# A change to a kernel

A Trainium2 kernel in raw Bass for eight cores. Each change is traced through the code before it is run; then its result is given, and at the end why.

## The inputs

From the reference program:

~~~python
kernel_name = 'mk_prb_d1_jaxref_1024_5dbbf7'
~~~

The reference program's inputs, by name, type and shape, before any split over the cores:

~~~text
L0_attn_x: float32 [32, 2048, 1024]
L0_attn_w_in: float32 [3072, 1024]
L0_attn_w_out: float32 [1024, 1024]
L0_ffn_weight_q: int8 [1024, 1024]
L0_ffn_weight_scale: float32 [1024]
L0_ffn_bias: float32 [1024]
~~~

## The kernel

This version passes the check below.

~~~python
import numpy as np
import ml_dtypes
import concourse.bass as bass
import concourse.mybir as mybir
from concourse.bass_utils import run_bass_kernel_spmd
from contextlib import ExitStack
F32 = mybir.dt.float32
BF16 = mybir.dt.bfloat16
I8 = mybir.dt.int8
U32 = mybir.dt.uint32
ALU = mybir.AluOpType
AF = mybir.ActivationFunctionType
AX = mybir.AxisListType.X
BF = ml_dtypes.bfloat16
H = 16
E = 1024
TOK = 512
NCORES = 8
SEQ = 2048
SLOPES = [2.0 ** (-(h + 1) * 8.0 / H) for h in range(H)]
MAGIC = 12582912.0
SCALE = 0.125
NE = 7
CENTER = 32.0
NPB = 5
PAIR2 = 3
NXR = 3
ENGS = ("sync", "tensor", "vector", "scalar", "gpsimd")
SEM_OF = {"tensor": "T", "vector": "V", "scalar": "S", "gpsimd": "G"}
TILES = [4, 0, 1, 2, 3]
STEPS = 5
SLOTS = 8
PER_BLOCK = STEPS * SLOTS
PLAN = [
    [("V", 0, 1), ("V", 0, 2), ("V", 0, 3), ("K", 2, 0), ("Q", 2, 0)],
    [("V", 1, 0), ("F", 0, 0), ("P", 0, 0), ("K", 3, 0), ("Q", 3, 0)],
    [("V", 1, 1), ("F", 0, 1), ("P", 0, 1), ("K", 4, 0), ("Q", 4, 0)],
    [("V", 1, 2), ("F", 1, 0), ("P", 1, 0), ("K", 5, 0), ("Q", 5, 0)],
    [("V", 1, 3), ("F", 1, 1), ("P", 1, 1), ("K", 6, 0), ("Q", 6, 0)],
    [("F", 2, 0), ("F", 2, 1), ("P", 2, 0), ("K", 7, 0), ("Q", 7, 0)],
    [("P", 2, 1), ("F", 3, 0), ("P", 3, 0), ("F", 3, 1), ("P", 3, 1)],
    [("K+", 0, 0), ("Q+", 0, 0), ("K+", 1, 0), ("Q+", 1, 0), ("V+", 0, 0)],
]
XN_LOAD = {(0, 0): 0, (1, 0): 1, (2, 0): 2, (3, 0): 3}
XN_STAT = {(1, 1): 0, (2, 1): 1, (3, 1): 2, (4, 1): 3}
XN_NORM = {(1, 2): 0, (2, 2): 1, (3, 2): 2, (4, 2): 3}
XN_AMAX = {(1, 4): 0, (2, 4): 1, (3, 4): 2, (4, 4): 3}
XN_TURN = {(6, 0): 0, (6, 1): 1, (6, 2): 2, (6, 3): 3}
XN_TURN_DMA = (5, 4)
XN_SCALES = (5, 0)
XR_LOAD_OWN = {(5, 0): 0, (7, 0): 1, (7, 3): 2}
XQ_MAKE_OWN = {(7, 1): 0}
XQ_TURN_OWN = {(7, 3): 0}
XR_LOAD = {(3, 0): 3}
XQ_MAKE = {(0, 2): 1, (1, 3): 2, (3, 2): 3}
XB_MAKE = {(0, 1): 0, (2, 3): 1, (4, 3): 2, (5, 2): 3}
XQ_TURN = {(0, 4): 1, (2, 3): 2, (4, 3): 3}
FROWS_AT = (2, 0)
LAST_SLOT = [("FO", 0, 0), ("FO", 0, 1), ("FO", 1, 0), ("FO", 1, 1), ("FO", 2, 0)]
END_PLAN = {(0, 0): ("F", 2, 1), (0, 2): ("F", 3, 0), (0, 3): ("F", 3, 1), (0, 4): ("P", 0, 0),
            (1, 0): ("P", 0, 1), (1, 1): ("P", 1, 0), (1, 2): ("P", 1, 1), (1, 3): ("P", 2, 0),
            (1, 4): ("P", 2, 1), (2, 0): ("P", 3, 0), (2, 1): ("P", 3, 1)}
LAST_LOAD = {(0, 1): 0, (0, 2): 1, (5, 0): 2, (6, 3): 3}
LAST_MAKE = {(4, 4): 0, (5, 3): 1, (6, 4): 2, (7, 2): 3}
LAST_TURN = {(5, 2): 0, (6, 3): 1, (7, 2): 2, (7, 4): 3}
LAST_BIAS = {(5, 2): 0, (6, 1): 1, (7, 1): 2}
END_BIAS = (0, 0)
FIRST_STAT = {(1, 0): 0, (1, 1): 1, (1, 2): 2, (1, 3): 3}
FIRST_AMAX = {(2, 0): 0, (2, 1): 1, (2, 2): 2, (2, 3): 3}
def _split3(x):
    out = []
    rest = np.asarray(x, np.float64)
    for _ in range(3):
        part = rest.astype(np.float32).astype(BF)
        out.append(part)
        rest = rest - part.astype(np.float64)
    return out
def _host_constants():
    c = {}
    c["ident"] = np.eye(128, dtype=BF)
    jj = np.arange(128)[None, :]
    pp = np.arange(128)[:, None]
    tri = np.zeros((128, 256), BF)
    tri[:, 0:128] = np.where(jj > pp, 0.0, 1.0).astype(BF)
    tri[:, 128:256] = np.where(jj < pp, 0.0, 1.0).astype(BF)
    c["tri"] = tri
    pos = np.arange(512, dtype=np.float64)
    er = np.zeros((2, NE, 2, PAIR2, 512), BF)
    for h in range(2 * PAIR2):
        s8 = 8.0 * SLOPES[h]
        keys = _split3(-s8 * (pos + CENTER + 256.0))
        for slot in range(2):
            sign = 1.0 if slot == 0 else -1.0
            off = _split3(np.full(512, sign * s8 * 256.0))
            rows = [np.full(512, s8).astype(BF)] + keys + off
            for r in range(NE):
                er[h % 2, r, slot, h // 2] = rows[r]
    c["erows"] = er.reshape(2, NE, 2 * PAIR2 * 512)
    kb = np.zeros((128, H - 2 * PAIR2, 8), np.float32)
    for h in range(2 * PAIR2, H):
        for chunk in range(8):
            kb[:, h - 2 * PAIR2, chunk] = SLOPES[h] * (256.0 - 128 * chunk - np.arange(128))
    c["kbias"] = kb.reshape(128, (H - 2 * PAIR2) * 8)
    one = np.ones(512, BF)
    q = pos.astype(np.float32).astype(BF)
    fr = np.zeros((3, NE, 2, 512), BF)
    for v, (qrow, sign) in enumerate([(np.zeros(512, BF), 1.0), (q, -1.0), (q, 1.0)]):
        rows = [qrow] + [one] * 3 + [(one * BF(sign)).astype(BF)] * 3
        for r in range(NE):
            fr[v, r, :] = rows[r][None, :]
    c["frows"] = fr.reshape(3, NE, 1024)
    return c
class Prog:
    def __init__(self, sem_names):
        self.ops = {e: [] for e in ENGS}
        self.cnt = {s: 0 for s in sem_names}
    def op(self, eng, fn, waits=(), inc=True):
        sem = SEM_OF[eng] if inc else None
        self.ops[eng].append((fn, list(waits), sem, 1))
        if sem is None:
            return None
        self.cnt[sem] += 1
        return (sem, self.cnt[sem])
    def dma(self, eng, dst, src, sem, waits=()):
        self.ops[eng].append((lambda e, d=dst, s=src: e.dma_start(out=d, in_=s), list(waits), sem, 16))
        self.cnt[sem] += 16
        return (sem, self.cnt[sem])
    def turn(self, dst, src, sem, waits=()):
        self.ops["sync"].append((lambda e, d=dst, s=src: e.dma_start_transpose(d, s), list(waits), sem, 16))
        self.cnt[sem] += 16
        return (sem, self.cnt[sem])
    def emit(self, block, sems):
        for eng_name in ENGS:
            ops_list = self.ops[eng_name]
            deco = {"sync": block.sync, "tensor": block.tensor, "vector": block.vector,
                    "scalar": block.scalar, "gpsimd": block.gpsimd}[eng_name]
            def body(eng, ops_list=ops_list):
                seen = {}
                for fn, waits, sem, amt in ops_list:
                    for (s, v) in waits:
                        if v > seen.get(s, 0):
                            eng.wait_ge(sems[s], v)
                            seen[s] = v
                    inst = fn(eng)
                    if sem is not None:
                        inst.then_inc(sems[sem], amt)
            deco(body)
def build_nc(n_seq=4, n_blk=4):
    nc = bass.Bass("TRN2", target_bir_lowering=False)
    NT = n_seq * n_blk
    def dram(name, shape, dt, kind="ExternalInput"):
        return nc.dram_tensor(name, shape, dt, kind=kind).ap()
    xh = dram("x", [NT * TOK, E], F32)
    outh = dram("out", [NT * TOK, E], F32, "ExternalOutput")
    w2h = dram("w2", [16, 128, 1024], F32)
    wvh = dram("wv", [2, 128, 4096], F32)
    wouth = dram("wout", [128, 8192], F32)
    wqh = dram("wq", [128, 8192], I8)
    wsbh = dram("wsb", [128, 1024], F32)
    biasbh = dram("biasb", [128, 1024], BF16)
    identh = dram("ident", [128, 128], BF16)
    trih = dram("tri", [128, 256], BF16)
    erowh = dram("erows", [2, NE, 2 * PAIR2 * 512], BF16)
    kbiash = dram("kbias", [128, (H - 2 * PAIR2) * 8], F32)
    frowh = dram("frows", [3, NE, 1024], BF16)
    w2bf = dram("w2bf", [16, 128, 1024], BF16, "Internal")
    with ExitStack() as ctx:
        def sb(name, shape, dt):
            return ctx.enter_context(nc.sbuf_tensor(name, shape, dt))
        wv_sb = sb("wv_sb", [128, 2 * 8 * 512], BF16)
        wout_sb = sb("wout_sb", [128, 8 * 1024], BF16)
        wq_sb = sb("wq_sb", [128, 8 * 1024], BF16)
        wqk = [sb(f"wqk{i}", [128, 1024], BF16) for i in range(4)]
        wsb_sb = sb("wsb_sb", [128, 1024], F32)
        biasb_sb = sb("biasb_sb", [128, 1024], BF16)
        ident_sb = sb("ident_sb", [128, 128], BF16)
        tri_sb = sb("tri_sb", [128, 256], BF16)
        xpre = [sb(f"xpre{i}", [128, 1024], F32) for i in range(2)]
        xn = [sb(f"xn{i}", [128, 1024], BF16) for i in range(4)]
        xres = [sb(f"xres{i}", [128, 1024], F32) for i in range(3)]
        xqt = sb("xqt", [128, 512], F32)
        xq = sb("xq", [128, 1024], BF16)
        xqfm = [sb(f"xqfm{i}", [128, 1024], BF16) for i in range(2)]
        xnfm = sb("xnfm", [128, 8 * 512], BF16)
        qa = sb("qa", [128, 4 * 512], BF16)
        qb = sb("qb", [128, 4 * 512], BF16)
        ka = sb("ka", [128, 2 * PAIR2 * 512], BF16)
        kb = sb("kb", [128, 2 * PAIR2 * 512], BF16)
        k2 = sb("k2", [128, 2 * (8 - PAIR2) * 512], BF16)
        q2 = sb("q2", [128, 2 * 512], BF16)
        kbias_sb = sb("kbias_sb", [128, (H - 2 * PAIR2) * 8], F32)
        vst = sb("vst", [128, 2 * 4 * 8 * 192], BF16)
        pbuf = [sb(f"p{i}", [128, 1024], BF16) for i in range(NPB)]
        ofm = [sb(f"ofm{i}", [128, 8 * 512], BF16) for i in range(2)]
        rbuf = sb("r", [128, 512], F32)
        ubuf = [sb(f"u{i}", [128, 512], F32) for i in range(4)]
        small = sb("small", [128, 122], F32)
        small_at = 0
        def cut(n, w):
            nonlocal small_at
            o = small_at
            small_at += n * w
            return [small[:, o + i * w:o + (i + 1) * w] for i in range(n)]
        stbn = cut(4, 12)
        mv = cut(4, 2)
        veps = cut(4, 1)
        negm = cut(3, 4)
        rstd = cut(3, 4)
        amx = cut(2, 4)
        xs = cut(3, 4)
        rxs = cut(1, 4)[0]
        alpha = cut(3, 4)
        mhalf = cut(1, 1)[0]
        def ps(name, cols):
            return ctx.enter_context(nc.psum_tensor(name, [128, cols], F32))
        sc = [ps(f"sc{i}", 1024) for i in range(2)]
        oa = ps("oa", 512)
        ob = ps("ob", 512)
        dn = [ps(f"dn{i}", 512) for i in range(2)]
        dma_sems = (["TN", "TQ0", "TQ1", "C", "CK", "CI", "CW", "CB", "XS2", "XS3", "WV0", "WV1", "WO", "WQ", "EA", "EB", "FA", "FB"]
                    + [f"W{i}" for i in range(4)] + [f"WG{i}" for i in range(4)] + [f"WS{i}" for i in range(4)]
                    + [f"XP{i}" for i in range(2)] + [f"XR{i}" for i in range(NXR)]
                    + [f"ST{i}" for i in range(8)])
        sem_names = ["T", "V", "S", "G"] + dma_sems
        sems = {s: ctx.enter_context(nc.semaphore(s)) for s in sem_names}
        P = Prog(sem_names)
        def kslot(h, slot, c0, w):
            t = ka if h % 2 == 0 else kb
            o = (slot * PAIR2 + h // 2) * 512 + c0
            return t[:, o:o + w]
        def k2slot(p, slot):
            o = (slot * (8 - PAIR2) + p - PAIR2) * 512
            return k2[:, o:o + 512]
        def q2tile(p):
            return q2[:, 512 * (p % 2):512 * (p % 2) + 512]
        def qtile(h, buf, c0, w):
            t = qa if h % 2 == 0 else qb
            return t[:, buf * 512 + c0:buf * 512 + c0 + w]
        def vlhs(h, slot, tc):
            o = ((slot * 4 + tc) * 8 + h // 2) * 192
            return vst[:, o:o + 128] if h % 2 == 0 else vst[:, o + 64:o + 192]
        def vdst(slot, tc, half):
            o = ((slot * 4 + tc) * 8 + half * 4) * 192
            v = vst[:, o:o + 768].rearrange("p (a c) -> p a c", a=4)
            first = v[:, :, 0:64]
            second = v[:, :, 128:192]
            return first, second
        def rows_of(t, tc):
            r = t * TOK + tc * 128
            return slice(r, r + 128)
        dn_free = [[], []]
        dn_next = 0
        sc_free = [[], []]
        o_free = []
        p_free = [[] for _ in range(NPB)]
        r_free = []
        u_free = [[] for _ in range(8)]
        wqk_free = [[] for _ in range(4)]
        wqk_ready = {}
        w2bf_done = {}
        k_done = {}
        q_done = {}
        v_done = {}
        k_seen = {}
        q_seen = {}
        v_seen = {}
        f_ready = {}
        ofm_done = {}
        ofm_free = [[], []]
        xnfm_ready = {}
        xnfm_free = []
        xpre_ready = {}
        xpre_free = [[], []]
        xn_ready = {}
        xn_free = [[] for _ in range(4)]
        xres_ready = {}
        xres_free = [[] for _ in range(NXR)]
        xb_ready = {}
        xq_ready = {}
        xq_free = []
        xqt_free = []
        xqfm_ready = {}
        xqfm_free = [[], []]
        stats = {}
        u_ready = {}
        sc_done = {}
        exp_done = {}
        mask_done = {}
        pv_plan = {}
        den_plan = {}
        norm_plan = {}
        after = []
        last_adds = []
        def xsrc(t, tc):
            return xpre[tc % 2] if t > 0 or tc < 2 else xres[tc - 2]
        ci_tok = P.dma("sync", ident_sb[:, :], identh, "CI")
        for tc in range(4):
            xpre_ready[(0, tc)] = P.dma("sync", xsrc(0, tc)[:, :], xh[rows_of(0, tc), :],
                                        f"XP{tc}" if tc < 2 else f"XS{tc}")
        z = []
        for t_, r0, r1 in [(ka, 64, 128), (kb, 0, 64)]:
            z.append(P.op("scalar", lambda e, a=t_, r0=r0, r1=r1: e.memzero(a[r0:r1, :])))
        for t_, r0, r1 in [(qa, 64, 128), (qb, 0, 64)]:
            z.append(P.op("scalar", lambda e, a=t_, r0=r0, r1=r1: e.memzero(a[r0:r1, :])))
        e_tok = [P.dma("sync", ka[64:64 + NE, :], erowh[0], "EA", waits=[z[0]]),
                 P.dma("sync", kb[0:NE, :], erowh[1], "EB", waits=[z[1]])]
        def load_frows(buf, variant, waits):
            a = P.dma("sync", qa[64:64 + NE, buf * 512:buf * 512 + 1024], frowh[variant], "FA", waits=waits)
            b = P.dma("sync", qb[0:NE, buf * 512:buf * 512 + 1024], frowh[variant], "FB")
            return [a, b]
        f_odd = load_frows(2, 2, [z[2], z[3]])
        f_even = load_frows(0, 0, f_odd)
        for buf in range(2):
            f_ready[buf] = f_even
            f_ready[2 + buf] = f_odd
        c_tok = P.dma("sync", tri_sb[:, :], trih, "C")
        kb_tok = P.dma("sync", kbias_sb[:, :], kbiash, "CK")
        late_c = {}
        def load_late_constants():
            late_c["wsb"] = P.dma("sync", wsb_sb[:, :], wsbh, "CW")
            late_c["biasb"] = P.dma("sync", biasb_sb[:, :], biasbh, "CB")
        QK = [(k, p) for p in range(8) for k in ("K", "Q")]
        def fc_of(seq):
            kind, p = QK[seq % 16]
            return 8 + p if kind == "K" else p
        def load_wqk(seq):
            if seq >= 16 * NT:
                return
            i = seq % 4
            if seq < 16:
                waits = wqk_free[i] + ([w2bf_done[seq - 4]] if seq >= 4 else [])
                wqk_ready[seq] = P.dma("gpsimd", wqk[i][:, :], w2h[fc_of(seq)], f"WG{i}", waits=waits)
                w2bf_done[seq] = P.dma("sync", w2bf[fc_of(seq)], wqk[i][:, :], f"WS{i}",
                                       waits=[wqk_ready[seq]])
            else:
                waits = list(wqk_free[i])
                if seq < 32:
                    waits += [w2bf_done[seq - 16], w2bf_done[12 + i]]
                wqk_ready[seq] = P.dma("sync", wqk[i][:, :], w2bf[fc_of(seq)], f"W{i}", waits=waits)
        g_half = P.op("gpsimd", lambda e: e.memset(mhalf[:, :], -0.5))
        for seq in range(4):
            i = seq
            wqk_ready[seq] = P.dma("gpsimd", wqk[i][:, :], w2h[fc_of(seq)], f"WG{i}")
        wv_tok = []
        ones_tok = []
        late_w = {}
        def load_wv0():
            wv_tok.append(P.dma("gpsimd", wv_sb[:, 0:4096], wvh[0], "WV0"))
        def set_ones():
            vones = vst[:, :].rearrange("p (a c) -> p a c", c=192)[:, :, 64:128]
            ones_tok.append(P.op("gpsimd", lambda e: e.memset(vones, 1.0)))
        def load_late_weights():
            wv_tok.append(P.dma("gpsimd", wv_sb[:, 4096:8192], wvh[1], "WV1"))
        def load_late_weights2():
            late_w["wq"] = P.dma("gpsimd", wq_sb[:, :], wqh, "WQ")
            late_w["wout"] = P.dma("gpsimd", wout_sb[:, :], wouth, "WO")
        for seq in range(4):
            w2bf_done[seq] = P.dma("sync", w2bf[fc_of(seq)], wqk[seq][:, :], f"WS{seq}",
                                   waits=[wqk_ready[seq]])
        def xn_load(t, tc):
            if (t, tc) not in xpre_ready:
                i = tc % 2
                xpre_ready[(t, tc)] = P.dma("sync", xpre[i][:, :], xh[rows_of(t, tc), :], f"XP{i}",
                                            waits=xpre_free[i])
        def xn_stat(t, tc):
            i, g = tc % 4, t % 3
            x = xsrc(t, tc)
            P.op("vector", lambda e: e.bn_stats(out=stbn[i][:, 0:6], in_=x[:, 0:512]),
                 waits=[xpre_ready[(t, tc)]], inc=False)
            v = P.op("vector", lambda e: e.bn_stats(out=stbn[i][:, 6:12], in_=x[:, 512:1024]))
            v = P.op("vector", lambda e: e.bn_aggr(out=mv[i][:, :], in_=stbn[i][:, :]), waits=[v])
            n = P.op("gpsimd", lambda e: e.tensor_scalar(
                out=negm[g][:, tc:tc + 1], in0=mv[i][:, 0:1], scalar1=-1.0, scalar2=0.0,
                op0=ALU.mult, op1=ALU.add), waits=[v])
            d = P.op("gpsimd", lambda e: e.tensor_scalar(
                out=x[:, :], in0=x[:, :], scalar1=negm[g][:, tc:tc + 1], scalar2=1.0,
                op0=ALU.add, op1=ALU.mult), waits=[n])
            stats[("d", t, tc)] = d
            ve = P.op("gpsimd", lambda e: e.tensor_scalar(
                out=veps[i][:, :], in0=mv[i][:, 1:2], scalar1=1e-5, scalar2=1.0,
                op0=ALU.add, op1=ALU.mult))
            stats[("rstd", t, tc)] = P.op("gpsimd", lambda e: e.tensor_tensor(
                out=rstd[g][:, tc:tc + 1], in0=veps[i][:, :], in1=mhalf[:, :], op=ALU.pow),
                waits=[ve, g_half])
        def xn_norm(t, tc):
            i, g = tc % 4, t % 3
            x = xsrc(t, tc)
            tok = P.op("gpsimd", lambda e: e.tensor_scalar(
                out=xn[tc][:, :], in0=x[:, :], scalar1=rstd[g][:, tc:tc + 1], scalar2=1.0,
                op0=ALU.mult, op1=ALU.mult),
                waits=[stats[("rstd", t, tc)], stats[("d", t, tc)]] + xn_free[tc])
            xn_ready[(t, tc)] = tok
        def xn_amax(t, tc):
            i, g = tc % 4, t % 3
            x = xsrc(t, tc)
            tok = P.op("vector", lambda e: e.tensor_reduce(
                out=amx[t % 2][:, tc:tc + 1], in_=x[:, :], axis=AX, op=ALU.max,
                apply_absolute_value=True), waits=[stats[("d", t, tc)]])
            if t == 0 and tc >= 2:
                xres_free[tc - 2][:] = [tok, xn_ready[(t, tc)]]
            else:
                xpre_free[tc % 2][:] = [tok, xn_ready[(t, tc)]]
            stats[("amx", t, tc)] = tok
        def xn_scales(t):
            g = t % 3
            v = P.op("vector", lambda e: e.tensor_tensor(
                out=rxs[:, :], in0=amx[t % 2][:, :], in1=rstd[g][:, :], op=ALU.mult),
                waits=[stats[("rstd", t, 3)], stats[("amx", t, 3)]])
            v = P.op("vector", lambda e: e.tensor_scalar(
                out=xs[g][:, :], in0=rxs[:, :], scalar1=1e-6, scalar2=1.0 / 127.0,
                op0=ALU.max, op1=ALU.mult), waits=[v])
            v = P.op("vector", lambda e: e.reciprocal(out=rxs[:, :], in_=xs[g][:, :]), waits=[v])
            v = P.op("vector", lambda e: e.tensor_tensor(
                out=alpha[g][:, :], in0=rxs[:, :], in1=rstd[g][:, :], op=ALU.mult), waits=[v])
            stats[("alpha", t)] = v
        def turn(src, ready):
            nonlocal dn_next
            b = dn_next % 2
            dn_next += 1
            bank = dn[b][:, :].bitcast(BF16)
            tok = None
            for ec in range(8):
                tok = P.op("tensor", lambda e, ec=ec: e.transpose(
                    bank[:, 128 * ec:128 * (ec + 1)], src[:, 128 * ec:128 * (ec + 1)], ident_sb[:, :]),
                    waits=(ready + [ci_tok] + dn_free[b]) if ec == 0 else (), inc=(ec == 7))
            return b, bank, tok
        def xn_turn_dma(t):
            for tc in range(4):
                dst = xnfm[:, :].rearrange("p (a b) -> p a b", b=512)[:, :, 128 * tc:128 * (tc + 1)]
                tok = P.turn(dst, xn[tc][:, :], "TN", [xn_ready[(t, tc)]] + xnfm_free)
            for tc in range(4):
                xn_free[tc] = [tok]
            xnfm_ready[t] = tok
        def xn_turn(t, tc):
            b, bank, tok = turn(xn[tc], [xn_ready[(t, tc)]])
            xn_free[tc] = [tok]
            def evac():
                dst = xnfm[:, :].rearrange("p (a b) -> p a b", b=512)[:, :, 128 * tc:128 * (tc + 1)]
                s = P.op("scalar", lambda e: e.copy(out=dst, in_=bank.rearrange("p (a b) -> p a b", a=8)),
                         waits=[tok] + xnfm_free)
                dn_free[b] = [s]
                xnfm_ready[t] = s
            after.append(evac)
        def xres_of(t, tc):
            if t == NT - 1 and tc < 2:
                return xpre[tc], xpre_free[tc], f"XP{tc}"
            i = (4 * t + (tc - 2 if t == NT - 1 else tc)) % NXR
            return xres[i], xres_free[i], f"XR{i}"
        def xr_load(t, tc):
            buf, free, sem = xres_of(t, tc)
            xres_ready[(t, tc)] = P.dma("sync", buf[:, :], xh[rows_of(t, tc), :], sem, waits=free)
        def xq_make(t, tc):
            buf, g = xres_of(t, tc)[0], t % 3
            for hf in range(2):
                cols = slice(512 * hf, 512 * hf + 512)
                a = P.op("gpsimd", lambda e, cols=cols: e.tensor_scalar(
                    out=xqt[:, :], in0=buf[:, cols], scalar1=negm[g][:, tc:tc + 1],
                    scalar2=alpha[g][:, tc:tc + 1], op0=ALU.add, op1=ALU.mult),
                    waits=[xres_ready[(t, tc)], stats[("alpha", t)]] + xqt_free)
                v = P.op("gpsimd", lambda e: e.tensor_scalar(
                    out=xqt[:, :], in0=xqt[:, :], scalar1=1.0, scalar2=MAGIC,
                    op0=ALU.mult, op1=ALU.add), waits=[a])
                v = P.op("gpsimd", lambda e, cols=cols: e.tensor_scalar(
                    out=xq[:, cols], in0=xqt[:, :], scalar1=1.0, scalar2=-MAGIC,
                    op0=ALU.mult, op1=ALU.add), waits=[v] + xq_free)
                xqt_free[:] = [v]
            xq_ready[(t, tc)] = v
            stats[("taken", t, tc)] = a
        def xq_bias(t, tc):
            buf = xres_of(t, tc)[0]
            for q in range(4):
                cols = slice(256 * q, 256 * q + 256)
                xb_ready[(t, tc)] = P.op("gpsimd", lambda e, cols=cols: e.tensor_tensor(
                    out=buf[:, cols], in0=buf[:, cols], in1=biasb_sb[:, cols], op=ALU.add),
                    waits=[late_c["biasb"], stats[("taken", t, tc)]])
        def xq_turn(t, tc):
            dst = xqfm[tc % 2][:, :].rearrange("p (a b) -> p a b", a=8)
            tok = P.turn(dst, xq[:, :], f"TQ{tc % 2}", [xq_ready[(t, tc)]] + xqfm_free[tc % 2])
            xq_free[:] = [tok]
            xqfm_ready[(t, tc)] = tok
        def group(n, lhs, rhs, waits):
            nonlocal dn_next
            b = dn_next % 2
            dn_next += 1
            tok = None
            for k in range(n):
                tok = P.op("tensor", lambda e, k=k: e.matmul(
                    out=dn[b][:, :], lhsT=lhs(k), rhs=rhs(k), start=(k == 0), stop=(k == n - 1)),
                    waits=(waits + dn_free[b]) if k == 0 else (), inc=(k == n - 1))
            return b, tok
        def group_kq(kind, t, p):
            seq = 16 * t + QK.index((kind, p))
            i = seq % 4
            b, tok = group(8, lambda k: wqk[i][:, 128 * k:128 * (k + 1)],
                           lambda k: xnfm[:, 512 * k:512 * (k + 1)],
                           [wqk_ready[seq], xnfm_ready[t]])
            wqk_free[i] = [tok]
            xnfm_free[:] = [tok]
            load_wqk(seq + 4)
            def evac():
                if p >= PAIR2:
                    if kind == "K":
                        dst, old = k2slot(p, t % 2), k_seen.get((t % 2, p), [])
                    else:
                        dst, old = q2tile(p), q_seen.get(("q2", p % 2), [])
                    v = P.op("vector", lambda e: e.tensor_copy(out=dst, in_=dn[b][:, :]), waits=[tok] + old)
                    dn_free[b] = [v]
                    (k_done if kind == "K" else q_done)[(t, p)] = [v]
                    return
                if kind == "K":
                    o = ((t % 2) * PAIR2 + p) * 512
                    da, db = ka[0:64, o:o + 512], kb[64:128, o:o + 512]
                    old = k_seen.get((t % 2, p), [])
                else:
                    buf = 2 * (t % 2) + p % 2
                    da, db = qa[0:64, buf * 512:buf * 512 + 512], qb[64:128, buf * 512:buf * 512 + 512]
                    old = q_seen.get(buf, [])
                s = P.op("scalar", lambda e: e.copy(out=da, in_=dn[b][0:64, :]), waits=[tok] + old)
                v = P.op("vector", lambda e: e.tensor_copy(out=db, in_=dn[b][64:128, :]), waits=[tok] + old)
                dn_free[b] = [s, v]
                (k_done if kind == "K" else q_done)[(t, p)] = [s, v]
            after.append(evac)
        def group_v(t, half, tc):
            b, tok = group(8, lambda k: xnfm[:, 512 * k + 128 * tc:512 * k + 128 * (tc + 1)],
                           lambda k: wv_sb[:, 4096 * half + 512 * k:4096 * half + 512 * (k + 1)],
                           [wv_tok[half], xnfm_ready[t]])
            xnfm_free[:] = [tok]
            def evac():
                first, second = vdst(t % 2, tc, half)
                src = dn[b][:, :].rearrange("p (a h d) -> p a h d", a=4, h=2)
                old = v_seen.get((t % 2, half), [])
                s = P.op("scalar", lambda e: e.copy(out=first, in_=src[:, :, 0, :]), waits=[tok] + old)
                s2 = P.op("scalar", lambda e: e.copy(out=second, in_=src[:, :, 1, :]))
                dn_free[b] = [s2]
                v_done[(t, half)] = s2
            after.append(evac)
        def u_of(t, tc, half):
            i = 2 * tc + half
            if t == NT - 1 and tc >= 2:
                return i, xn[i - 4][:, :].bitcast(F32)
            return i % 4, ubuf[i % 4][:, :]
        def group_f(t, tc, half):
            b, tok = group(8, lambda k: xqfm[tc % 2][:, 128 * k:128 * (k + 1)],
                           lambda k: wq_sb[:, 1024 * k + 512 * half:1024 * k + 512 * (half + 1)],
                           [xqfm_ready[(t, tc)], late_w["wq"]])
            xqfm_free[tc % 2] = [tok]
            ui, u = u_of(t, tc, half)
            g = t % 3
            cols = slice(512 * half, 512 * half + 512)
            def evac():
                v = P.op("vector", lambda e: e.scalar_tensor_tensor(
                    out=u[:, :], in0=dn[b][:, :], scalar=xs[g][:, tc:tc + 1],
                    in1=wsb_sb[:, cols], op0=ALU.mult, op1=ALU.mult),
                    waits=(xn_free[ui - 4] if ui >= 4 else []) + [tok, late_c["wsb"]] + u_free[ui])
                dn_free[b] = [v]
                u_ready[(t, tc, half)] = v
                if t == NT - 1:
                    last_adds.append((t, tc, half))
            after.append(evac)
        def add_rows(t, tc, half, ready):
            _, u = u_of(t, tc, half)
            buf, free, _ = xres_of(t, tc)
            for q in range(2):
                a = P.op("gpsimd", lambda e, q=q: e.tensor_tensor(
                    out=u[:, 256 * q:256 * q + 256], in0=u[:, 256 * q:256 * q + 256],
                    in1=buf[:, 512 * half + 256 * q:512 * half + 256 * q + 256], op=ALU.add),
                    waits=[ready, xb_ready[(t, tc)]])
            free[:] = [a]
            return a
        def group_p(t, tc, half):
            of = ofm[t % 2]
            b, tok = group(8, lambda k: of[:, 512 * k + 128 * tc:512 * k + 128 * (tc + 1)],
                           lambda k: wout_sb[:, 1024 * k + 512 * half:1024 * k + 512 * (half + 1)],
                           [ofm_done[(t, 7)], late_w["wout"]])
            ofm_free[t % 2] = [tok]
            ui, u = u_of(t, tc, half)
            cols = slice(512 * half, 512 * half + 512)
            def evac():
                v = P.op("vector", lambda e: e.tensor_tensor(
                    out=u[:, :], in0=dn[b][:, :], in1=u[:, :], op=ALU.add),
                    waits=[tok, u_ready[(t, tc, half)]])
                dn_free[b] = [v]
                a = v if t == NT - 1 else add_rows(t, tc, half, v)
                st = P.dma("sync", outh[rows_of(t, tc), 512 * half:512 * half + 512], u[:, :],
                           f"ST{ui}", waits=[a])
                u_free[ui] = [st]
            after.append(evac)
        def dense(t, item):
            kind, a, c = item
            if kind in ("K", "Q", "V"):
                if 0 <= t < NT:
                    group_v(t, a, c) if kind == "V" else group_kq(kind, t, a)
            elif kind in ("K+", "Q+", "V+"):
                if t + 1 < NT:
                    group_v(t + 1, a, c) if kind == "V+" else group_kq(kind[0], t + 1, a)
            elif kind == "FO":
                group_f(t, a, c)
            elif 1 <= t:
                group_f(t - 1, a, c) if kind == "F" else group_p(t - 1, a, c)
        def parts(t, j):
            first = t % n_blk == 0
            if j == 4:
                return [(4, 0, 512)]
            if j == 3:
                return [] if first else [(3, 0, 512)]
            cut = 128 * (j + 1)
            return ([] if first else [(j, 0, cut)]) + [(j + 5, cut, 512)]
        def key_of(t, c):
            return (t % 2, c - 4) if c >= 4 else ((t - 1) % 2, c)
        def scores(b, t, p, j):
            todo = parts(t, j)
            if not todo:
                return
            buf = 2 * (t % 2) + p % 2
            waits = (sc_free[b % 2] + k_done[(t, p)] + q_done[(t, p)] + f_ready[buf] + e_tok)
            tok = None
            for hp in range(2):
                h = 2 * p + hp
                for (c, c0, c1) in todo:
                    slot, tc = key_of(t, c)
                    last = hp == 1 and c == todo[-1][0]
                    tok = P.op("tensor", lambda e, h=h, slot=slot, tc=tc, c0=c0, c1=c1, hp=hp: e.matmul(
                        out=sc[b % 2][:, 512 * hp + c0:512 * hp + c1],
                        lhsT=kslot(h, slot, 128 * tc, 128), rhs=qtile(h, buf, c0, c1 - c0),
                        start=True, stop=True), waits=waits, inc=last)
                    waits = ()
            sc_done[b] = tok
            q_seen[buf] = [tok]
            for slot in range(2):
                k_seen[(slot, p)] = [tok]
        def scores2(b, t, p, j):
            todo = parts(t, j)
            if not todo:
                return
            waits = sc_free[b % 2] + k_done[(t, p)] + q_done[(t, p)]
            if t % n_blk:
                waits = waits + k_done[(t - 1, p)]
            tok = None
            for (c, c0, c1) in todo:
                slot, tc = key_of(t, c)
                for hp in range(2):
                    r = slice(64 * hp, 64 * hp + 64)
                    tok = P.op("tensor", lambda e, r=r, slot=slot, tc=tc, c0=c0, c1=c1, hp=hp: e.matmul(
                        out=sc[b % 2][:, 512 * hp + c0:512 * hp + c1],
                        lhsT=k2slot(p, slot)[r, 128 * tc:128 * tc + 128], rhs=q2tile(p)[r, c0:c1],
                        start=True, stop=True, tile_position=(64 * hp, 0)),
                        waits=waits, inc=(hp == 1 and c == todo[-1][0]))
                    waits = ()
            sc_done[b] = tok
            q_seen[("q2", p % 2)] = [tok]
            for slot in range(2):
                k_seen[(slot, p)] = [tok]
        def exps2(b, t, p, j):
            todo = parts(t, j)
            waits = [sc_done.get(b), kb_tok] + p_free[b % NPB]
            for (c, c0, c1) in todo:
                for hp in range(2):
                    o = (2 * (p - PAIR2) + hp) * 8 + c
                    tok = P.op("scalar", lambda e, c0=c0, c1=c1, hp=hp, o=o: e.activation(
                        out=pbuf[b % NPB][:, 512 * hp + c0:512 * hp + c1],
                        in_=sc[b % 2][:, 512 * hp + c0:512 * hp + c1], func=AF.Exp,
                        bias=kbias_sb[:, o:o + 1], scale=SCALE),
                        waits=waits, inc=(hp == 1 and c == todo[-1][0]))
                    waits = ()
            if todo:
                exp_done[b] = tok
                sc_free[b % 2] = [tok]
        def exps(b, t, j):
            todo = parts(t, j)
            if not todo:
                return
            c0 = todo[0][1]
            pt = pbuf[b % NPB][:, :].rearrange("p (h c) -> p h c", h=2)[:, :, c0:512]
            st = sc[b % 2][:, :].rearrange("p (h c) -> p h c", h=2)[:, :, c0:512]
            exp_done[b] = P.op("scalar", lambda e: e.activation(out=pt, in_=st, func=AF.Exp, scale=SCALE),
                               waits=[sc_done[b]] + p_free[b % NPB])
            sc_free[b % 2] = [exp_done[b]]
        def mask(b, t, j):
            todo = parts(t, j)
            if not todo:
                return
            first = t % n_blk == 0
            if j == 4:
                c0, m0, w = 0, 128, 128
            elif j == 3:
                c0, m0, w = 384, 0, 128
            elif first:
                c0, m0, w = 128 * (j + 1), 128, 128
            else:
                c0, m0, w = 128 * j, 0, 256
            pt = pbuf[b % NPB][:, :].rearrange("p (h c) -> p h c", h=2)[:, :, c0:c0 + w]
            m = tri_sb[:, m0:m0 + w].unsqueeze(1).to_broadcast([128, 2, w])
            mask_done[b] = P.op("vector", lambda e: e.tensor_tensor(out=pt, in0=pt, in1=m, op=ALU.mult),
                                waits=[exp_done[b], c_tok])
        def pv(bp, t, p, j, last):
            todo = parts(t, j)
            waits = [mask_done[bp], v_done[(t, p // 4)]] + ones_tok + (o_free if j == TILES[0] else [])
            if t % n_blk:
                waits.append(v_done[(t - 1, p // 4)])
            tok = None
            for hp in range(2):
                h = 2 * p + hp
                bank = oa if hp == 0 else ob
                for n, (c, c0, c1) in enumerate(todo):
                    slot, tc = key_of(t, c)
                    end = n == len(todo) - 1
                    tok = P.op("tensor", lambda e, h=h, slot=slot, tc=tc, c0=c0, c1=c1, hp=hp, bank=bank,
                               end=end: e.matmul(
                        out=bank[:, c0:c1], lhsT=vlhs(h, slot, tc),
                        rhs=pbuf[bp % NPB][:, 512 * hp + c0:512 * hp + c1],
                        start=(j == TILES[0]), stop=(last and end)),
                        waits=waits, inc=(hp == 1 and end))
                    waits = ()
            p_free[bp % NPB] = [tok]
            for slot in range(2):
                v_seen[(slot, p // 4)] = [tok]
            return tok
        def den(t, p, tok):
            r = rbuf
            P.op("scalar", lambda e: e.activation(out=r[0:64, :], in_=oa[64:128, :], func=AF.Ln),
                 waits=[tok] + r_free, inc=False)
            s = P.op("scalar", lambda e: e.activation(out=r[64:128, :], in_=ob[0:64, :], func=AF.Ln))
            return P.op("scalar", lambda e: e.activation(out=r[:, :], in_=r[:, :], func=AF.Exp, scale=-1.0),
                        waits=[s])
        def norm(t, p, tok):
            r = rbuf
            dst = ofm[t % 2]
            old = ofm_free[t % 2] if p == 0 else []
            P.op("vector", lambda e: e.tensor_tensor(
                out=dst[0:64, 512 * p:512 * (p + 1)], in0=oa[0:64, :], in1=r[0:64, :], op=ALU.mult),
                waits=[tok] + old, inc=False)
            v = P.op("vector", lambda e: e.tensor_tensor(
                out=dst[64:128, 512 * p:512 * (p + 1)], in0=ob[64:128, :], in1=r[64:128, :], op=ALU.mult))
            o_free[:] = [v]
            r_free[:] = [v]
            ofm_done[(t, p)] = v
        last_mask = None
        for t in range(-1, NT + 1):
            for slot in range(SLOTS):
                for i in range(STEPS):
                    b = PER_BLOCK * (t + 1) + STEPS * slot + i
                    at = (slot, i)
                    own = 0 <= t < NT
                    j = TILES[i]
                    halves = own and slot >= PAIR2
                    if own and not halves:
                        scores(b, t, slot, j)
                    first2 = slot == PAIR2 and i == 0
                    if halves and (b % 2 == 0 or first2):
                        for n in range(b, b + 2 - b % 2):
                            scores2(n, t, (n % PER_BLOCK) // STEPS, TILES[n % STEPS])
                    if halves and b % 2 == 1:
                        exps2(b, t, slot, j)
                    todo, after[:] = list(after), []
                    for f in todo:
                        f()
                    if b in norm_plan:
                        norm(*norm_plan.pop(b))
                    if last_mask is not None:
                        mask(*last_mask)
                        last_mask = None
                    if b in den_plan:
                        tp, pp, tok = den_plan.pop(b)
                        norm_plan[b + 1] = (tp, pp, den(tp, pp, tok))
                    if own:
                        if not halves:
                            exps(b, t, j)
                        elif b % 2 == 0:
                            exps2(b, t, slot, j)
                        last_mask = (b, t, j)
                        n_tiles = [k for k in TILES if parts(t, k)]
                        if j in n_tiles:
                            beat = b - i + {0: 4, 1: 4, 2: 5, 3: 5, 4: 6}[i]
                            pv_plan.setdefault(beat, []).append((b, t, slot, j, j == n_tiles[-1]))
                    if t == NT:
                        if at in END_PLAN:
                            dense(t, END_PLAN[at])
                    else:
                        dense(t, LAST_SLOT[i] if t == NT - 1 and slot == 7 else PLAN[slot][i])
                    if 0 < t + 1 < NT and at == XN_TURN_DMA:
                        xn_turn_dma(t + 1)
                    if t + 1 == 0 and at in XN_TURN:
                        xn_turn(t + 1, XN_TURN[at])
                    load_at, make_at, turn_at = (
                        (LAST_LOAD, LAST_MAKE, LAST_TURN) if t == NT - 1
                        else (XR_LOAD_OWN, XQ_MAKE_OWN, XQ_TURN_OWN))
                    if own and at in turn_at:
                        xq_turn(t, turn_at[at])
                    if 0 <= t - 1 < NT - 1 and at in XQ_TURN:
                        xq_turn(t - 1, XQ_TURN[at])
                    for (bp, tp, pp, jp, lastp) in pv_plan.pop(b, []):
                        tok = pv(bp, tp, pp, jp, lastp)
                        if lastp:
                            base = bp - TILES.index(jp)
                            den_plan[base + 7] = (tp, pp, tok)
                    if t + 1 < NT:
                        if at in XN_LOAD:
                            xn_load(t + 1, XN_LOAD[at])
                        stat_at, norm_at, amax_at = (
                            (XN_STAT, XN_NORM, XN_AMAX) if t >= 0 else (FIRST_STAT, FIRST_STAT, FIRST_AMAX))
                        if at in stat_at:
                            xn_stat(t + 1, stat_at[at])
                        if at in norm_at:
                            xn_norm(t + 1, norm_at[at])
                        if at in amax_at:
                            xn_amax(t + 1, amax_at[at])
                        if at == XN_SCALES:
                            xn_scales(t + 1)
                    if own and at in load_at:
                        xr_load(t, load_at[at])
                    if own and at in make_at:
                        xq_make(t, make_at[at])
                    if 0 <= t - 1 < NT - 1:
                        if at in XR_LOAD:
                            xr_load(t - 1, XR_LOAD[at])
                        if at in XQ_MAKE:
                            xq_make(t - 1, XQ_MAKE[at])
                        if at in XB_MAKE:
                            xq_bias(t - 1, XB_MAKE[at])
                    for item in [k for k in last_adds if (k[0], k[1]) in xb_ready]:
                        last_adds.remove(item)
                        u_ready[item] = add_rows(*item, u_ready[item])
                    if t == NT - 1 and at in LAST_BIAS:
                        xq_bias(t, LAST_BIAS[at])
                    if t == NT and at == END_BIAS:
                        xq_bias(t - 1, 3)
                    if t == -1 and at == (1, 1):
                        load_wv0()
                    if t == -1 and at == (3, 0):
                        set_ones()
                    if t == 0 and at == (2, 0):
                        load_late_constants()
                    if t == -1 and at == (7, 0):
                        load_late_weights()
                    if t == 0 and at == (4, 0):
                        load_late_weights2()
                    if own and at == FROWS_AT and t % 2 == 1 and t + 1 < NT:
                        fr = load_frows(0, 0 if (t + 1) % n_blk == 0 else 1, q_seen[0] + q_seen[1])
                        f_ready[0] = f_ready[1] = fr
        for f in after:
            f()
        P.ops["sync"].append((lambda e: e.nop(), [(s, P.cnt[s]) for s in dma_sems if P.cnt[s]], None, 1))
        block = ctx.enter_context(nc.Block())
        P.emit(block, sems)
    return nc
def _shard_inputs(L0_attn_x, L0_attn_w_in, L0_attn_w_out, L0_ffn_weight_q,
                  L0_ffn_weight_scale, L0_ffn_bias, n_seq=4, n_cores=NCORES):
    x = np.ascontiguousarray(np.asarray(L0_attn_x, np.float32))
    w_in = np.asarray(L0_attn_w_in, np.float32)
    w_out = np.asarray(L0_attn_w_out, np.float32)
    wq = np.asarray(L0_ffn_weight_q, np.int8)
    ws = np.asarray(L0_ffn_weight_scale, np.float32)
    bi = np.asarray(L0_ffn_bias, np.float32)
    w_inT = np.ascontiguousarray(w_in.T)
    w2 = np.ascontiguousarray(
        w_inT.reshape(8, 128, 24, 128).transpose(2, 1, 0, 3)[0:16].reshape(16, 128, 1024))
    wv = np.ascontiguousarray(
        w_inT[:, 2048:3072].reshape(8, 128, 2, 512).transpose(2, 1, 0, 3).reshape(2, 128, 4096))
    wout = np.ascontiguousarray(w_out.T.reshape(8, 128, 1024).transpose(1, 0, 2).reshape(128, 8192))
    wqT = np.ascontiguousarray(wq.T.reshape(8, 128, 1024).transpose(1, 0, 2).reshape(128, 8192))
    wsb = np.ascontiguousarray(np.broadcast_to(ws[None, :], (128, 1024)))
    biasb = np.ascontiguousarray(np.broadcast_to(bi[None, :], (128, 1024)).astype(BF))
    consts = _host_constants()
    shared = dict(w2=w2, wv=wv, wout=wout, wq=wqT, wsb=wsb, biasb=biasb, **consts)
    in_maps = []
    for c in range(n_cores):
        m = dict(shared)
        m["x"] = np.ascontiguousarray(x[c * n_seq:(c + 1) * n_seq].reshape(n_seq * SEQ, E))
        in_maps.append(m)
    return in_maps
def kernel(L0_attn_x, L0_attn_w_in, L0_attn_w_out, L0_ffn_weight_q,
           L0_ffn_weight_scale, L0_ffn_bias):
    in_maps = _shard_inputs(L0_attn_x, L0_attn_w_in, L0_attn_w_out,
                            L0_ffn_weight_q, L0_ffn_weight_scale, L0_ffn_bias)
    nc = build_nc(n_seq=4, n_blk=4)
    res = run_bass_kernel_spmd(nc, in_maps, core_ids=list(range(NCORES)))
    out = np.concatenate([r["out"].reshape(4, SEQ, E) for r in res.results], axis=0)
    return np.ascontiguousarray(out.astype(np.float32))
~~~

## The check

Each version is built for the chip and then run in the instruction-level simulator with its race detector on. The run must end, and the outputs must be finite and agree with the reference within bounds. A version can fail by a data race, a semaphore race, a deadlock, NaN or inf, wrong values, a read of memory that it has not written, or a refusal by the build. The simulator fills memory that was never written with NaN and refuses most reads of bytes that still belong to an earlier tile. The race detector takes semaphore waits and drains, with what follows from them, as order. Queue order serves between TensorE's matmuls and transposes, except in the row-tile case below; on another engine it does not order a compute instruction's write after an earlier compute instruction's read, whatever the distance. It also counts as data races, when nothing orders them, two engines on one PSUM bank and 32-partition quadrant, reads included; two matmuls from different row tiles of one tiling mode into one bank and quadrant; and two Pool instructions in which different Q7 cores both read or both write the same 16 partitions, the cores being counted from each operand's start partition. A wait on an engine's compute instruction covers its earlier compute instructions. Most reads of SBUF or PSUM bytes last written under another tensor's name are refused, padding included.

## Change 1, to the kernel above

~~~diff
--- before.py
+++ after.py
@@ -30,13 +30,15 @@
 TILES = [4, 0, 1, 2, 3]
 STEPS = 5
 SLOTS = 8
+PV_BEAT = {0: 4, 1: 4, 2: 5, 3: 5, 4: 6}
+PV_BEAT_ODD = {0: 4, 1: 4, 2: 5, 3: 5, 4: 5}
 PER_BLOCK = STEPS * SLOTS
 PLAN = [
     [("V", 0, 1), ("V", 0, 2), ("V", 0, 3), ("K", 2, 0), ("Q", 2, 0)],
-    [("V", 1, 0), ("F", 0, 0), ("P", 0, 0), ("K", 3, 0), ("Q", 3, 0)],
-    [("V", 1, 1), ("F", 0, 1), ("P", 0, 1), ("K", 4, 0), ("Q", 4, 0)],
-    [("V", 1, 2), ("F", 1, 0), ("P", 1, 0), ("K", 5, 0), ("Q", 5, 0)],
-    [("V", 1, 3), ("F", 1, 1), ("P", 1, 1), ("K", 6, 0), ("Q", 6, 0)],
+    [("V", 1, 0), ("F", 0, 0), ("V", 1, 1), ("K", 3, 0), ("Q", 3, 0)],
+    [("V", 1, 2), ("P", 0, 0), ("V", 1, 3), ("K", 4, 0), ("Q", 4, 0)],
+    [("F", 0, 1), ("P", 0, 1), ("F", 1, 0), ("K", 5, 0), ("Q", 5, 0)],
+    [("P", 1, 0), ("F", 1, 1), ("P", 1, 1), ("K", 6, 0), ("Q", 6, 0)],
     [("F", 2, 0), ("F", 2, 1), ("P", 2, 0), ("K", 7, 0), ("Q", 7, 0)],
     [("P", 2, 1), ("F", 3, 0), ("P", 3, 0), ("F", 3, 1), ("P", 3, 1)],
     [("K+", 0, 0), ("Q+", 0, 0), ("K+", 1, 0), ("Q+", 1, 0), ("V+", 0, 0)],
@@ -51,10 +53,10 @@
 XR_LOAD_OWN = {(5, 0): 0, (7, 0): 1, (7, 3): 2}
 XQ_MAKE_OWN = {(7, 1): 0}
 XQ_TURN_OWN = {(7, 3): 0}
-XR_LOAD = {(3, 0): 3}
-XQ_MAKE = {(0, 2): 1, (1, 3): 2, (3, 2): 3}
+XR_LOAD = {(3, 3): 3}
+XQ_MAKE = {(0, 2): 1, (1, 3): 2, (4, 2): 3}
 XB_MAKE = {(0, 1): 0, (2, 3): 1, (4, 3): 2, (5, 2): 3}
-XQ_TURN = {(0, 4): 1, (2, 3): 2, (4, 3): 3}
+XQ_TURN = {(0, 4): 1, (3, 2): 2, (4, 4): 3}
 FROWS_AT = (2, 0)
 LAST_SLOT = [("FO", 0, 0), ("FO", 0, 1), ("FO", 1, 0), ("FO", 1, 1), ("FO", 2, 0)]
 END_PLAN = {(0, 0): ("F", 2, 1), (0, 2): ("F", 3, 0), (0, 3): ("F", 3, 1), (0, 4): ("P", 0, 0),
@@ -241,10 +243,8 @@
             return vst[:, o:o + 128] if h % 2 == 0 else vst[:, o + 64:o + 192]
         def vdst(slot, tc, half):
             o = ((slot * 4 + tc) * 8 + half * 4) * 192
-            v = vst[:, o:o + 768].rearrange("p (a c) -> p a c", a=4)
-            first = v[:, :, 0:64]
-            second = v[:, :, 128:192]
-            return first, second
+            v = vst[:, o:o + 768].rearrange("p (a h d) -> p a h d", a=4, h=3)
+            return v[:, :, 0:3:2, :]
         def rows_of(t, tc):
             r = t * TOK + tc * 128
             return slice(r, r + 128)
@@ -526,11 +526,10 @@
                            [wv_tok[half], xnfm_ready[t]])
             xnfm_free[:] = [tok]
             def evac():
-                first, second = vdst(t % 2, tc, half)
-                src = dn[b][:, :].rearrange("p (a h d) -> p a h d", a=4, h=2)
                 old = v_seen.get((t % 2, half), [])
-                s = P.op("scalar", lambda e: e.copy(out=first, in_=src[:, :, 0, :]), waits=[tok] + old)
-                s2 = P.op("scalar", lambda e: e.copy(out=second, in_=src[:, :, 1, :]))
+                s2 = P.op("scalar", lambda e: e.copy(
+                    out=vdst(t % 2, tc, half), in_=dn[b][:, :].rearrange("p (a h d) -> p a h d", a=4, h=2)),
+                    waits=[tok] + old)
                 dn_free[b] = [s2]
                 v_done[(t, half)] = s2
             after.append(evac)
@@ -770,7 +769,7 @@
                         last_mask = (b, t, j)
                         n_tiles = [k for k in TILES if parts(t, k)]
                         if j in n_tiles:
-                            beat = b - i + {0: 4, 1: 4, 2: 5, 3: 5, 4: 6}[i]
+                            beat = b - i + (PV_BEAT_ODD if halves and slot % 2 else PV_BEAT)[i]
                             pv_plan.setdefault(beat, []).append((b, t, slot, j, j == n_tiles[-1]))
                     if t == NT:
                         if at in END_PLAN:
@@ -792,7 +791,7 @@
                         tok = pv(bp, tp, pp, jp, lastp)
                         if lastp:
                             base = bp - TILES.index(jp)
-                            den_plan[base + 7] = (tp, pp, tok)
+                            den_plan[base + (6 if pp >= PAIR2 and pp % 2 else 7)] = (tp, pp, tok)
                     if t + 1 < NT:
                         if at in XN_LOAD:
                             xn_load(t + 1, XN_LOAD[at])
~~~

### Trace

**Step 1, the diff by hunk.**
- `PV_BEAT` and `PV_BEAT_ODD` hold the iteration offsets of the pv matmuls. The odd table moves i=4 from 6 to 5.
- `PLAN` moves V(1,1..3) into slots 1 and 2, and moves P(0,0), F(0,1), P(0,1), F(1,0) and P(1,0) later. K and Q stay. Touches dn banks, vst, xqfm, u0..u3, xres.
- `XR_LOAD` goes (3,0)→(3,3), make 3 (3,2)→(4,2), turn 2 (2,3)→(3,2), turn 3 (4,3)→(4,4). Touches xres, xq, xqfm, XR, TQ0, TQ1.
- `vdst` returns one 4-D view, and `group_v` evacuates with one scalar copy instead of two.
- `beat` picks the odd table for slots 3, 5, 7. `den_plan` uses base+6 for pairs 3, 5, 7. Touches oa, ob, rbuf, pbuf.

**Step 2, pv beats.** Take slot 3 of a t with t%4≠0, with base odd. The beats give i=0,1 at base+4 and i=2,3,4 at base+5. Is `mask_done[base+4]` set in time? Iteration base+5 runs `mask(*last_mask)` for base+4 before the `pv_plan.pop` loop, so the entry exists and pv waits on it. The exp for base+4 is the odd-b `exps2`, emitted at base+4 ahead of that mask. The list at base+5 is in append order j=1,2,3, so `last` falls on j=3. `start` is true only for j=4, which covers 0..512 first.

For t%4==0, j=3 has no parts. `n_tiles` ends at j=2 (i=3), which has beat 5, and `base = bp - 3` is right.

**Step 3, den and norm.** `den_plan[base+6]` is written in iteration base+5, so the pop at base+6 finds it. An entry written at or after its own iteration would be lost. Could that happen for an even slot? It has its last pv at base+6 at the latest and den at base+7, as before. The two conditions (`halves and slot % 2`, and `pp >= PAIR2 and pp % 2`) select the same pairs 3, 5, 7.

Norm for odd slots lands at base+7. The next slot's first pv is at base+9 and waits on `o_free`, which that norm set. Even slot: norm base+8, next pv base+9. Keys do not collide: an even slot's den is at base+7 and the following odd one at base+11.

For rbuf, den waits `r_free`; the previous norm is at base_prev+8 = base+3, already emitted. On oa and ob, scalar reads follow the T token, vector reads follow den's token, and PE writes follow the norm's token. No two engines meet on a bank.

**Step 4, pbuf reuse.** Does `exps2(b+5)` see the right `p_free`? Its earliest emission is iteration b+5. pv(b) is at b+4, b+3, b+3, b+2 for i=0..3, and at b+1 or b+2 for i=4. All are earlier.

**Step 5, slot 7 across the block edge.** The last pv falls in block t+1 at (0,0), den at (0,1), norm at (0,2). `ofm_done[(t,7)]` is read first by P(0,0) at (2,1), or by END_PLAN's (0,4) when t+1 is NT. Both are later.

**Step 6, V moved earlier.** V(1,0) at (1,0) evacuates at (1,1), into vst slot t%2, half 1. Its last readers are block t-1's pair 7 matmuls. Is their token in `v_seen[(t%2,1)]`? pv sets it for both slots at (0,0), before (1,1). Pairs 0 to 3 of block t change only the key for half 0. V(1,3) at (2,2) evacuates at (2,3), ahead of pair 4's first pv at (4,4). At t=0, `wv_tok[1]` was appended at t=-1, (7,0). All xnfm readers still precede `xn_turn_dma` at (5,4), the last being Q 7 there.

**Step 7, the merged copy.** 768 = 4·3·64, so h=0,1,2 start at columns 0, 64, 128 of each 192. `0:3:2` takes h=0 and 2, giving [128,4,2,64]. The source is 512 = 4·2·64. Element (a,0,d) goes to column 192a+d and (a,1,d) to 192a+128+d, the same bytes as the two old copies. The ones at 64:128 stay untouched.

The partition comes from dim 0, and three free dimensions fit the 4-D operand layout in the Trainium skill's SBUF page. The source is fp32 PSUM read by ScalarE and the output is bf16 SBUF, both legal. The single instruction carries `[tok] + old`, so no wait is lost with the removed one. The lambda's t, tc, half and b are locals of one `group_v` call. How the builder rounds a stepped slice's count is not printed; ordinary slicing gives 2.

**Step 8, xq and xqfm.** Order in block t for t-1: make 1 (0,2), turn 1 (0,4), make 2 (1,3), turn 2 (3,2), make 3 (4,2), turn 3 (4,4). Each make follows the previous turn, which sets `xq_free`. Turn 2 overwrites xqfm[0], whose last reader F(0,1) is at (3,0). Turn 3 overwrites xqfm[1], whose last reader F(1,1) is at (4,1). Both tokens are in `xqfm_free`. F(2,0) at (5,0) and F(3,0) at (6,1) follow their turns.

In the last block, (4,4) holds both turn 3 of NT-2 and `LAST_MAKE` 0. Turns are emitted before makes, so that make waits on turn 3. Own turn 0 at (5,2) follows F(2,1) at (5,1). All transposes stay on the sync queue: one stream.

**Step 9, xres.** (t-1,3) shares its buffer with (t-1,0). Its load at (3,3) needs the add of P(0,1), issued at (3,1) and evacuated at (3,2), so `free` holds it. At (3,0) it would have held an older token. Own load 0 at (5,0) reuses (t-1,1); P(1,1) at (4,2) evacuates at (4,3). `LAST_LOAD` (5,0) uses that same buffer. Loads at (7,0) and (7,3) follow P(2,1) at (6,0) and P(3,1) evacuated at (7,0). Bias 3 at (5,2) has `taken` from (4,2); P(3,0) comes at (6,2). The XR waits chain through the adds, so each increment follows the earlier wait.

**Step 10, u buffers.** Each F precedes its P: (1,1)/(2,1), (3,0)/(3,1), (3,2)/(4,0), (4,1)/(4,2). F(0,1) evacuates at (3,1) and sets `u_ready` before P(0,1) evacuates at (3,2). F(2,0) at (5,0), F(2,1) at (5,1), F(3,0) at (6,1) and F(3,1) at (6,3) come after the stores of P(0,0), P(0,1), P(1,0), P(1,1).

**Step 11, statistics under the later make 3.** It now follows the block's last `xn_stat` (4,1), so the vector waits on `d` no longer cover it. What orders its reads of negm and alpha [(t-1)%3] before block t+1 rewrites them? For negm, the Pool's next op waits `[a]`, so the later Pool write is ordered. For alpha, the vector write is at (5,0) of t+1. F(3,1)'s evacuation at (6,4) of block t waits the ST3 store of P(1,1), whose Pool add at (4,3) follows make 3. That closes it.

**Step 12, deadlock.** Every wait names a token emitted earlier in the one program order, the moved entries included, so no cycle can form. dn users keep at most two groups an iteration, on alternate banks, each evacuated in the next.

**Step 13, weighing.** No fault was found. The riskiest new accesses are the merged vst write, closed by `waits=[tok] + old` and the 0/128 offsets, and the load into xres at (3,3), closed by `free[:] = [a]` from P(0,1) at (3,2). The remaining doubt is the builder's treatment of the stepped slice. The forecast is a pass.

Verdict before the run: it passes the check (chance of passing: 91 in 100).

### Result

The version passed the check. It also gave the right result on a Trainium2 chip.

## Why change 1 passed

A near version failed with a data race:

~~~text
RaceCondition: Single-core race (core 0)
WRITE(xq) without proper synchronization with prior op READ(xq) that updates TQ1 to 480, but this WRITE only waited on TQ1 >= 464. The prior op is SDMA packets on HWDGE queue of SP (qSPDynamicHW) engines 0,1,2,3,4,5,6,7,8,9,10,11,12,13,14,15 (#642 on engine 0).
Prior Instruction I-1216 :  SP DmaTransposeAnt out=[dt.bfloat16@xqfm1_set:[[1024, 128], [128, 8], [1, 128]]] in=[dt.bfloat16@xq_set:[[1024, 128], [1, 1024]]] tile_src_rows=16 tile_src_cols=128  update:S[TQ1]+=16
[cut]
~~~

From that version to this one:

~~~diff
--- before.py
+++ after.py
@@ -57,5 +57,5 @@
 XQ_MAKE = {(0, 2): 1, (1, 3): 2, (4, 2): 3}
 XB_MAKE = {(0, 1): 0, (2, 3): 1, (4, 3): 2, (5, 2): 3}
-XQ_TURN = {(0, 4): 1, (3, 2): 2, (5, 0): 3}
+XQ_TURN = {(0, 4): 1, (3, 2): 2, (4, 4): 3}
 FROWS_AT = (2, 0)
 LAST_SLOT = [("FO", 0, 0), ("FO", 0, 1), ("FO", 1, 0), ("FO", 1, 1), ("FO", 2, 0)]
~~~

The scratch tile `xq` is single. `xq_make` writes it under `xq_free`, and only `xq_turn` refreshes that list, so each turn must be emitted before the next make. The change moves make 3 to (4,2) and turn 3 to (4,4).

The tight place is the last block, t=15. There `LAST_MAKE = {(4, 4): 0, ...}` puts make (15,0) in the same iteration as turn (14,3). It holds because `xq_turn(t - 1, XQ_TURN[at])` stands earlier in the loop body than `xq_make(t, make_at[at])`. The make's `waits=[v] + xq_free` then names turn 3's token.

The near version had turn 3 at (5,0), after that make. Blocks t=0 to 14 send odd rows 1 and 3 through TQ1: 30 turns, 480 counts. The message's READ "updates TQ1 to 480" is thus turn (14,3). Turn (14,1) gives 464, all that the WRITE had behind it on TQ1. `xq_free` still held turn (14,2)'s TQ0 token. The message does not print the writer; it is likely the Pool write of `xq_make(15, 0)`. In earlier blocks the own make is at (7,1), after either placing.

The rule that this write needs a wait that covers the earlier DMA read comes from the message. The Trainium skill's DMA page likewise makes the completion semaphore the ordering an author has.

The trace in hindsight. The forecast was right. Step 8 decided it: it placed turn 3 and `LAST_MAKE` 0 together at (4,4) and read off that "Turns are emitted before makes", the order the near version lost.

Step 11 is false where it says "the vector waits on `d` no longer cover it". In block t+1, `xn_amax` at (1,4) waits on the `d` token of the statistics at (1,1), a Pool instruction later than make 3 at (4,2) of block t, and before `xn_scales` at (5,0). Those waits do cover the alpha rewrite; the ST3 chain is a second cover.

Step 7 left open the builder's count for `0:3:2`. The simulator pass and the right result on the chip settle it at two blocks.

To carry over. When a table entry moves the read of a single-buffered tile whose free list only that read refreshes, check that it is still emitted before the next write in every block, the last block's separate table included, down to the order of calls within one iteration.
